# A change to a kernel

A Trainium2 kernel in raw Bass. Each change is traced through the code before it is run; then its result is given, and at the end why.

## The inputs

The reference program's inputs, by name, type and shape:

~~~text
x: float32 [3125, 128]
src: int32 [50000]
dst: int32 [50000]
edge_attr_32: float32 [50000, 32]
L0_gnn_W1: float32 [512, 128]
L0_gnn_b1: float32 [512]
L0_gnn_W2: float32 [128, 512]
L0_gnn_b2: float32 [128]
L1_gnn_epsilon: float32 [1]
L1_gnn_We: float32 [32, 128]
L1_gnn_be: float32 [128]
L1_gnn_W1: float32 [128, 128]
L1_gnn_b1: float32 [128]
L1_gnn_g1: float32 [128]
L1_gnn_beta1: float32 [128]
L1_gnn_W2: float32 [128, 128]
L1_gnn_b2: float32 [128]
L1_gnn_g2: float32 [128]
L1_gnn_beta2: float32 [128]
L2_gnn_W1: float32 [128, 128]
L2_gnn_b1: float32 [128]
L2_gnn_W2: float32 [128, 128]
L2_gnn_b2: float32 [128]
L3_gnn_Mw: float32 [3, 128, 256]
L3_gnn_Mb: float32 [3, 128]
L3_gnn_Uw: float32 [3, 128, 1664]
L3_gnn_Ub: float32 [3, 128]
L3_gnn_bn_g: float32 [3, 128]
L3_gnn_bn_b: float32 [3, 128]
L3_gnn_mix_w: float32 [3, 128, 128]
L3_gnn_mix_b: float32 [3, 128]
L3_gnn_ln_g: float32 [3, 128]
L3_gnn_ln_b: float32 [3, 128]
~~~

## The kernel

This version passes the check below. Parts that the changes do not touch are left out, as marked.

~~~python
from contextlib import ExitStack
import numpy as np
import concourse.bass as bass
from concourse import mybir
F32 = mybir.dt.float32
BF16 = mybir.dt.bfloat16
F16 = mybir.dt.float16
I32 = mybir.dt.int32
ALU = mybir.AluOpType
ACT = mybir.ActivationFunctionType
AX = mybir.AxisListType
RMAX = bass.bass_isa.ReduceOp.max
ds = bass.ds
P = 128
N = 3125
E = 50000
D = 128
NB = -(-N // P)
NP = NB * P
# ... lines 20 to 23 left out
NW = NP // WD
KEYS = NB * WD
LAYERS = 3
GB = 5
NG = NB // GB
# ... lines 29 to 32 left out
CB = 512
NCB = -(-NP // CB)
# ... lines 35 to 37 left out
TC = 4
EC = 9
ET = 3
EG = -(-(-(-E // P)) // EC)
NT = -(-(-(-E // P)) // ET)
EL = -(-E // P) - EC * (EG - 1)
ETURNS = [NB // 3, (EG - 2 - 3 * (NB // 3)) // 3]
assert EG - 2 == 3 * sum(ETURNS) and -(-E // P) <= TC * P
# ... lines 46 to 52 stand in the diff
Q = 4
GT = -(-T // Q)
RING = 4
PAIRS = -(-NB // 2)
FINISHED = {2: 7 * NB, 3: 9 * NB, 4: 11 * NB}
def cols_of(g):
    return range(Q * g, min(T, Q * g + Q))
def loads_before(layer, slot):
# ... lines 61 to 70 left out
WEIGHTS = {
    "L0_W1T": [P, HID], "L0_b1": [P, HC], "L0_W2T": [P, HC, D],
    "L1_W1": [P, D], "L1_W2": [P, D], "L1_cols": [P, 7],
    "L2_W1": [P, D], "L2_W2": [P, D],
# ... lines 75 to 81 left out
def gnn_kernel(nc, ins, out):
    at_part = [nc.dram_tensor(f"at_part{i}", [NB, P, NB * P], BF16, kind="Internal").ap() for i in range(2)]
    a_dram = nc.dram_tensor("a_dram", [NP, D], F32, kind="Internal").ap()
    x3_dram = nc.dram_tensor("x3_dram", [P, NB, D], F32, kind="Internal").ap()
    scan_dram = nc.dram_tensor("scan_dram", [EP + 1, 2 * D], F32, kind="Internal").ap()
    sel_dram = nc.dram_tensor("sel_dram", [P, NP], F32, kind="Internal").ap()
    sums_dram = nc.dram_tensor("sums_dram", [EP + 1, D], F32, kind="Internal").ap()
    with ExitStack() as ctx:
        def sb(name, shape, dt):
            return ctx.enter_context(nc.sbuf_tensor(name, shape, dt))
        def sem(name):
            return ctx.enter_context(nc.semaphore(name))
        psum = ctx.enter_context(nc.psum_tensor("psum", [P, 8 * 512], F32))
        identity = sb("identity", [P, P], F32)
# ... lines 96 to 107 left out
        weights = {name: sb("w_" + name, shape, F32) for name, shape in WEIGHTS.items()}
# ... lines 109 to 119 left out
        stats = sb("stats", [P, NB, 6], F32)
        mv = sb("mv", [P, NB, 2], F32)
        rstd = sb("rstd", [P, NB], F32)
        std = sb("std", [P, NB], F32)
        cstats = sb("cstats", [P, 7, 6], F32)
        cmv = sb("cmv", [P, 2], F32)
        cstd = sb("cstd", [P, 1], F32)
        cscale = sb("cscale", [P, 1], F32)
# ... lines 128 to 133 stand in the diff
        def sbb(name, shape, dt):
            return bctx.enter_context(nc.sbuf_tensor(name, shape, dt))
        line_ones = sbb("line_ones", [P, LT], F32)
        places = sbb("places", [P, LT], F32)
        turn_of = sbb("turn_of", [P, LT], F32)
        upto = sbb("upto", [P, P], F32)
        window_ends = sbb("window_ends", [P, 2], F32)
        lane = sbb("lane", [P, 1], F32)
# ... lines 142 to 176 left out
        sums = sbb("sums", [P, NW], F32)
# ... lines 178 to 184 left out
        row_below = sbb("row_below", [P, NP], F16)
# ... lines 186 to 194 left out
        hs = sb("hs", [P, NB, 6, D], BF16)
        slab = [sb(f"slab{i}", [P, NB * P], BF16) for i in range(3)]
        slab_rest = sb("slab_rest", [P, NB * P], BF16)
        agg = sb("agg", [P, NB, D], F32)
        g = sb("g", [P, NB, D], F32)
        ft = sb("ft", [P, NP], F32)
        ft2 = sb("ft2", [P, NP], F32)
        turned = sb("turned", [P, 2, 4 * D], F32)
# ... lines 203 to 234 left out
        s_dve = sem("s_dve")
# ... lines 236 to 288 left out
        s_hi = sem("s_hi")
        s_r1 = sem("s_r1")
        s_mid = sem("s_mid")
# ... lines 292 to 298 left out
        s_trc = sem("s_trc")
        s_mm = sem("s_mm")
        s_res = sem("s_res")
# ... lines 302 to 309 left out
        s_mixed = sem("s_mixed")
        s_leak = sem("s_leak")
        s_rstd = sem("s_rstd")
        s_leaked = sem("s_leaked")
        s_added = sem("s_added")
        s_norm = sem("s_norm")
        s_hid = sem("s_hid")
        s_hidr = sem("s_hidr")
# ... lines 318 to 323 stand in the diff
        s_merged = sem("s_merged")
        s_y = sem("s_y")
        s_e = sem("s_e")
        s_grp = sem("s_grp")
        s_bu = sem("s_bu")
        s_ab = sem("s_ab")
        s_a_out = sem("s_a_out")
        s_gat = [sem(f"s_gat{i}") for i in range(RING)]
# ... lines 332 to 365 left out
        def bank(i):
            return psum[:, i * 512:(i + 1) * 512]
# ... lines 368 to 377 left out
        def turned_at(b):
            return turned[:, b % 3 // 2, b % 3 % 2 * P:b % 3 % 2 * P + P]
        def beside_edges(eng, c, body, group, normal=None, unroll=False, opening=None):
# ... lines 381 to 416 left out
        def _(sp):
# ... lines 418 to 422 left out
            for name in ONCE:
                sp.dma_start(weights[name][:], ins["in_" + name]).then_inc(s_w, 16)
# ... lines 425 to 613 left out
        def _(dve):
            made = [0]
            def step(ins_):
                made[0] += 1
                ins_.then_inc(s_dve, 1)
                dve.wait_ge(s_dve, made[0])
# ... lines 620 to 666 left out
            for c in range(TC):
                last = V.tensor_scalar(pick[:, c, :], tile_at[:], lane[:, 0:1], float(c * P), ALU.subtract,
# ... lines 669 to 716 left out
            groups_done = [0]
            def by_groups(op):
                for b in range(NB):
                    ins_ = op(b)
                    if b % GB == GB - 1:
                        ins_.then_inc(s_group, 1)
                groups_done[0] += NG
                dve.wait_ge(s_group, groups_done[0])
                dve.sem_inc(s_rows, 1)
            def split(n, source, at):
                for i in range(NG):
                    group = slice(GB * i, GB * i + GB)
                    dve.wait_ge(s_hi, NG * n + (i + 1))
                    V.tensor_tensor(agg[:, group, :], source[:, group, :], hs[:, group, at, :],
                                    ALU.subtract).then_inc(s_r1, 1)
                for i in range(NG):
                    group = slice(GB * i, GB * i + GB)
                    dve.wait_ge(s_mid, NG * n + (i + 1))
                    V.tensor_tensor(hs[:, group, at + 2, :], agg[:, group, :], hs[:, group, at + 1, :],
                                    ALU.subtract).then_inc(s_hs, 1)
                dve.wait_ge(s_hs, NG * n + NG)
# ... lines 738 to 750 left out
            def normal_rows(i, part, n=3):
                now = slice(3 * i, 3 * i + n)
                if part == 3:
                    dve.wait_ge(s_fin, 4 * (3 * i + n) + finished[0])
                    for k in range(n):
                        last = V.bn_aggr(row(mv, 3 * i + k), row(stats, 3 * i + k))
                    last.then_inc(s_ln_stats, 1)
                elif part == 0:
                    dve.wait_ge(s_ln_std, i + 1)
                    V.reciprocal(rstd[:, now], std[:, now]).then_inc(s_ln_rstd, 1)
                    dve.wait_ge(s_ln_rstd, i + 1)
                    for k in range(n):
                        last = V.tensor_scalar(row(x, 3 * i + k), row(agg, 3 * i + k), row(mv, 3 * i + k)[:, 0:1],
                                               rstd[:, ds(3 * i + k, 1)], ALU.subtract, ALU.mult)
                    last.then_inc(s_ln_x, 1)
                elif part == 1:
                    dve.wait_ge(s_ln_hi, i + 1)
                    V.tensor_tensor(agg[:, now, :], x[:, now, :], hs[:, now, 3, :], ALU.subtract).then_inc(s_ln_rest, 1)
                else:
                    dve.wait_ge(s_ln_mid, i + 1)
                    V.tensor_tensor(hs[:, now, 5, :], agg[:, now, :], hs[:, now, 4, :], ALU.subtract).then_inc(s_ln_lo, 1)
# ... lines 772 to 775 left out
            def gather_sums(c, *finish, behind=None, late=0):
                def take(b, slot, turn):
                    dve.wait_ge(s_spmm, NB * c + b + 4)
                    V.tensor_reduce(row(agg, b), bank(slot)[:, 0:3 * D].rearrange("p (s f) -> p f s", s=3),
                                    AX.X, ALU.add).then_inc(s_agg, 1)
                    dve.wait_ge(s_agg, NB * c + b + 4)
                    for j, next_step in enumerate(finish):
                        if j:
                            dve.wait_ge(s_fin, len(finish) * b + (finished[0] + j))
                        next_step(b, row(agg, b)).then_inc(s_fin, 1)
                if c == 0:
                    beside_edges(dve, c, take, edge_chain)
                elif c == 1:
# ... lines 789 to 805 left out
            def layer_norm(source, stds):
                if source is not None:
                    for b in range(NB):
                        last = V.bn_stats(stats[:, b, :], source[:, b, :])
                    step(last)
                for b in range(NB):
                    last = V.bn_aggr(mv[:, b, :], stats[:, b, :])
                last.then_inc(s_rows, 1)
                dve.wait_ge(s_std, stds)
                step(V.reciprocal(rstd[:], std[:]))
            def normalized(target, source):
                return lambda b: V.tensor_scalar(target[:, b, :], source[:, b, :], mv[:, b, 0:1], rstd[:, b:b + 1],
# ... lines 818 to 829 stand in the diff
                    dve.wait_ge(s_mm, base + (b + 1))
                    take(b, bank(4 + b % 2)).then_inc(s_res, 1)
            step(V.tensor_scalar(d_self[:], deg[:], 1.0, None, ALU.add))
            V.tensor_scalar(some[:], deg[:], 0.5, None, ALU.is_ge).then_inc(s_rows, 1)
            cols, rows3 = weights["L1_cols"], weights["rows"]
            dve.wait_ge(s_w, 16 * (1 + len(ONCE)))
            V.tensor_scalar(one_eps[:], cols[:, 6:7], 1.0, None, ALU.add)
            V.tensor_tensor(std[:], end_f[:], deg[:], ALU.subtract)
# ... lines 838 to 841 left out
            step(V.scalar_tensor_tensor(std[:], pk[:], float(T), std[:], ALU.mult, ALU.subtract))
            V.scalar_tensor_tensor(pk[:], std[:], 0.5, pk[:], ALU.is_ge, ALU.mult)
# ... lines 844 to 846 left out
            dve.wait_ge(s_std, 1)
            step(V.tensor_scalar(log4[:], log4[:], 0.25, None, ALU.mult))
            V.reciprocal(inv4[:], log4[:])
            V.reciprocal(rdeg[:], d_self[:])
            step(V.reciprocal(dinv[:], root[:]))
# ... lines 852 to 858 left out
            by_groups(lambda b: V.tensor_scalar(g[:, b, :], x[:, b, :], dinv[:, b:b + 1], None, ALU.mult))
            split(0, g, 0)
            gather_sums(0, plus(g), times(dinv),
                        lambda b, rows: V.tensor_scalar(ft2[:, ds(b * P, P)], iota_p[:], pk[:, ds(b, 1)], None,
                                                        ALU.is_equal))
            dve.sem_inc(s_sel, 1)
            dve.sem_inc(s_rows, 1)
            results(0, NB, lambda b, ps: V.tensor_scalar(g[:, b, :], ps[:, 0:D], dinv[:, b:b + 1], None, ALU.mult))
            dve.wait_ge(s_res, NB)
            dve.sem_inc(s_rows, 1)
            split(1, g, 0)
            gather_sums(1, plus(g),
                        lambda b, rows: V.scalar_tensor_tensor(rows, rows, dinv[:, ds(b, 1)], rows3[:, 0, :],
                                                               ALU.mult, ALU.add),
                        lambda b, rows: V.scalar_tensor_tensor(rows, rows, 0.0, row(x, b), ALU.max, ALU.add),
                        lambda b, rows: V.bn_stats(row(stats, b), rows))
            dve.sem_inc(s_rows, 2)
            dve.wait_ge(s_eends, 16 * NB)
            def result_of(base, r, take):
                dve.wait_ge(s_mm, base + (r + 1))
                take(r, bank(3 + r % 3)[:, P:2 * P]).then_inc(s_res, 1)
                dve.wait_ge(s_res, base + (r + 1))
            def first_hidden(b):
                r = b - 3
                if r >= 0:
                    result_of(NB, r, lambda r, ps: V.tensor_scalar(blk(ft, r), ps, cols[:, 0:1], None, ALU.add))
                    if r % (CB // P) == CB // P - 1 or r == NB - 1:
                        ins_ = chunk_stats(ft, r // (CB // P))
                        if r == NB - 1:
                            step(ins_)
            gather_sums(2, plus(edge_sum),
                        lambda b, rows: V.scalar_tensor_tensor(rows, row(x, b), one_eps[:, 0:1], rows,
                                                               ALU.mult, ALU.add),
                        behind=first_hidden, late=3)
# ... lines 893 to 920 stand in the diff
                if 0 <= r < NB:
                    dve.wait_ge(s_ln_hi, ahead + r + 1)
                    V.tensor_tensor(agg[:, r, :], g[:, r, :], hs[:, r, 3, :], ALU.subtract).then_inc(s_ln_rest, 1)
                r = b - 5
                if 0 <= r < NB:
                    dve.wait_ge(s_ln_mid, ahead + r + 1)
                    V.tensor_tensor(hs[:, r, 5, :], agg[:, r, :], hs[:, r, 4, :], ALU.subtract).then_inc(s_ln_lo, 1)
            gather_sums(3, plus(x), times(rdeg), behind=leaky_and_split, late=5)
            dve.wait_ge(s_ln_lo, ahead + NB)
            dve.sem_inc(s_r1, NG)
            dve.sem_inc(s_hs, NG)
            dve.sem_inc(s_rows, 2)
# ... lines 933 to 939 stand in the diff
                r = b - 4
                if 0 <= r < NB:
                    dve.wait_ge(s_ln_std, ahead + r + 1)
                    step(V.reciprocal(rstd[:, r:r + 1], std[:, r:r + 1]))
                    V.tensor_scalar(x[:, r, :], agg[:, r, :], mv[:, r, 0:1], rstd[:, r:r + 1], ALU.subtract,
                                    ALU.mult).then_inc(s_ln_x, 1)
            gather_sums(4, plus(g), times(rdeg), behind=layer_out, late=4)
            dve.wait_ge(s_ln_x, ahead + 2 * NB)
            dve.sem_inc(s_rows, 3)
            lrows, lcols = weights["L3_rows"], weights["L3_cols"]
            def take_g(l, i):
                dve.wait_ge(s_gm, NG * l + i + 1)
                at = 2048 + 1024 * (i % 2)
                V.tensor_copy(flat(g)[:, GB * D * i:GB * D * (i + 1)], psum[:, at:at + GB * D]).then_inc(s_g, 1)
# ... lines 954 to 965 left out
            for l in range(LAYERS):
# ... lines 967 to 972 left out
                V.tensor_copy(cstats[:, 0, 0:1], dinv[:, 0:1]).then_inc(s_rows, 1)
                V.tensor_tensor(ft[:], flat(g), flat(g), ALU.mult).then_inc(s_rows, 1)
                dve.wait_ge(s_rows, told(2))
                split(2 * l + 4, g, 0)
                split(2 * l + 5, ft[:].rearrange("p (b f) -> p b f", b=NB), 3)
                dve.wait_ge(s_lw, 16 * len(LATER) * l + 16 * len(LATER))
                dve.wait_ge(s_ab, NB * l + NB)
                def both_sums(b, odd):
                    n = NB * l + b
                    dve.wait_ge(s_spmm, n + (NB * 5 + 4))
                    for k in range(2):
                        last = V.tensor_reduce(var_tmp[:, k, :], bank(2 + 2 * odd + k)[:, 0:3 * D].rearrange(
                            "p (s f) -> p f s", s=3), AX.X, ALU.add)
                    last.then_inc(s_agg, 1)
                def variances(b):
# ... lines 988 to 990 left out
                    V.tensor_tensor(var_tmp[:, 1, :], var_tmp[:, 1, :], ft[:, ds(b * D, D)], ALU.add).then_inc(s_var, 1)
# ... lines 992 to 997 left out
                    V.tensor_tensor(var_tmp[:, 3, :], var_tmp[:, 1, :], var_tmp[:, 2, :], ALU.subtract).then_inc(
# ... lines 999 to 1002 left out
                def take_part(b):
                    n = NB * l + b
                    u0 = ft2[:, ds(b * D, D)]
                    ps = bank(7)
                    dve.wait_ge(s_vmm, n + 2)
                    V.tensor_tensor(row(edge_sum, b), row(edge_sum, b), lrows[:, 0, :], ALU.add)
                    V.scalar_tensor_tensor(u0, ps[:, D:2 * D], log4[:, ds(b, 1)], u0, ALU.mult, ALU.add).then_inc(
# ... lines 1010 to 1014 left out
                    V.tensor_tensor(u0, ps[:, 0:D], u0, ALU.add).then_inc(s_take, 1)
                    dve.wait_ge(s_take, 3 * n + 6)
                    V.tensor_tensor(u0, u0, lrows[:, 1, :], ALU.add).then_inc(s_vu, 1)
                def columns(turn, k):
# ... lines 1019 to 1026 left out
                    for j in range(n):
# ... lines 1028 to 1039 left out
                        V.scalar_tensor_tensor(at[:, D:2 * D], before[:, D:2 * D], mark, rows,
                                               ALU.subtract, ALU.min).then_inc(s_run, 1)
# ... lines 1042 to 1066 left out
                for e, (first_op, then_op) in enumerate(((ALU.add, ALU.max), (ALU.add, ALU.min))):
                    last = V.tensor_tensor_scan(carry_t[:, e, 1:P + 1], mask_turn[:, e, :], bank(0)[:, e * P:(e + 1) * P],
# ... lines 1069 to 1086 left out
                for i in range(PAIRS):
                    at = slice(2 * i, min(NB, 2 * i + 2))
                    ps = bank(2 + i % 4).rearrange("p (b s f) -> p b s f", b=2, s=2)[:, 0:at.stop - at.start]
# ... lines 1090 to 1095 left out
                for b in range(NB):
# ... lines 1097 to 1101 left out
                    ps = bank(2 + b % 2)
# ... lines 1103 to 1108 left out
                    if b >= 3 and (b - 3) % (CB // P) == CB // P - 1:
                        dve.wait_ge(s_act, NB * l + (b - 2))
                        last = chunk_stats(flat(edge_sum), (b - 3) // (CB // P))
                dve.wait_ge(s_act, NB * l + NB)
                for i in range((NB - 3) // (CB // P), NCB):
                    last = chunk_stats(flat(edge_sum), i)
# ... lines 1115 to 1133 left out
                for j in range(NCB):
                    at = slice(4 * j, min(NB, 4 * j + 4))
                    rows, ps = agg[:, at, :], bank(j)[:, 0:(at.stop - at.start) * D].rearrange("p (b f) -> p b f", f=D)
# ... lines 1137 to 1141 left out
                for b in range(NB):
                    last = V.bn_aggr(mv[:, b, :], stats[:, b, :])
# ... lines 1144 to 1174 left out
        def _(act):
            A = nc.scalar
# ... lines 1177 to 1189 left out
            with act.Fori(0, NB) as b:
                for h in range(2):
# ... lines 1192 to 1204 left out
                    if h == 0:
# ... lines 1206 to 1208 left out
                        for k in range(2):
                            last = A.activation(below[:, k, :], rows, ACT.Relu, bias=node[:, k, ds(b, 1)], scale=-1.0,
# ... lines 1211 to 1216 left out
            def split(n, source, at, groups=None, between=None):
                for i in range(NG):
                    group = slice(GB * i, GB * i + GB)
                    if groups is not None:
                        act.wait_ge(s_group, groups + (i + 1))
                    A.copy(hs[:, group, at, :], source[:, group, :]).then_inc(s_hi, 1)
                    if between:
                        between()
                for i in range(NG):
                    group = slice(GB * i, GB * i + GB)
                    act.wait_ge(s_r1, NG * n + (i + 1))
                    A.copy(hs[:, group, at + 1, :], agg[:, group, :]).then_inc(s_mid, 1)
                    if between:
                        between()
            def turned_blocks(trs, trcs, mms, width):
                for b in range(NB):
                    act.wait_ge(s_tr, trs + (b + 1))
                    if b >= 2:
                        act.wait_ge(s_mm, mms + (b - 1))
                    A.copy(turned[:, b % 2, 0:width], bank(b % 2)[:, 0:width]).then_inc(s_trc, 1)
            def edge_features(e, slot, use, n):
# ... lines 1238 to 1241 left out
                for q in range(-(-n // ET)):
# ... lines 1243 to 1245 left out
                    A.activation(esum[:, slot, ET * q:ET * q + m, :].rearrange("p j f -> p (j f)"),
                                 bank(5 + q)[:, 0:m * D], ACT.Relu).then_inc(s_ef, 1)
# ... lines 1248 to 1251 left out
            def root_of(rows, target, source, e):
                act.wait_ge(s_rows, rows)
                A.activation(target, source, ACT.Sqrt, bias=eps[:, e:e + 1]).then_inc(s_std, 1)
            act.wait_ge(s_flag, 2)
            act.dma_start(scan_dram[EP:EP + 1, :], far_row[:]).then_inc(s_far, 16)
            act.wait_ge(s_rows, 1)
            A.activation(log4[:], d_self[:], ACT.Ln, bias=ones[:, 0:1])
            A.activation(root[:], d_self[:], ACT.Sqrt).then_inc(s_std, 1)
            split(0, g, 0, groups=0)
            beside_edges(act, 0, None, edge_features)
            cols = weights["L1_cols"]
            for i in range(NB + 1):
                if i < NB:
# ... lines 1265 to 1267 left out
                    A.copy(turned[:, i % 2, 0:D], bank(i % 2)[:, 0:D]).then_inc(s_trc, 1)
                if i >= 1:
                    b = i - 1
                    act.wait_ge(s_hid, b + 1)
                    if b >= 2:
                        act.wait_ge(s_mm, b - 1)
                    for k in range(HC):
                        last = A.activation(hidden[:, b % 2, k, :], bank(2 + b % 2)[:, k * P:(k + 1) * P], ACT.Relu,
                                            bias=weights["L0_b1"][:, k:k + 1])
                    last.then_inc(s_hidr, 1)
            act.wait_ge(s_rows, 4)
            sel_groups = [0]
            def copy_sel():
                i = sel_groups[0]
                if i < NG:
                    act.wait_ge(s_sel_turned, i + 1)
                    at = 1024 * (i % 2)
                    A.copy(ft[:, GB * P * i:GB * P * (i + 1)], psum[:, at:at + GB * P]).then_inc(s_sel_copy, 1)
                sel_groups[0] += 1
            def normal_rows(i, part, n=3):
                now = ds(3 * i, n)
                if part == 0:
                    act.wait_ge(s_ln_stats, i + 1)
                    A.activation(std[:, now], mv[:, now, 1:2].rearrange("p b s -> p (b s)"), ACT.Sqrt,
                                 bias=eps[:, 0:1]).then_inc(s_ln_std, 1)
                    act.wait_ge(s_ln_x, i + 1)
                    A.copy(hs[:, now, 3, :], x[:, now, :]).then_inc(s_ln_hi, 1)
                elif part == 1:
                    act.wait_ge(s_ln_rest, i + 1)
                    A.copy(hs[:, now, 4, :], agg[:, now, :]).then_inc(s_ln_mid, 1)
            split(1, g, 0, between=copy_sel)
            beside_edges(act, 1, None, edge_features, normal_rows)
            act.wait_ge(s_eback, 1)
            A.copy(ecarry[:], bank(7)[:, 0:P]).then_inc(s_ecarry, 1)
            for part in range(2):
                normal_rows(NB // 3, part, 1)
            act.sem_inc(s_std, 1)
            def sel_block(b, slot, turn):
                act.wait_ge(s_prime, 1)
                act.wait_ge(s_spmm, NB * 2 + b + 1)
                A.copy(hidden[:, 0, slot, :], ft[:, ds(b * P, P)]).then_inc(s_sel_now, 1)
            def copy_turned(b, trs, mms):
                act.wait_ge(s_tr, trs + (b + 1))
                if b >= 3:
                    act.wait_ge(s_mm, mms + (b - 2))
                A.copy(turned_at(b), bank(3 + b % 3)[:, 0:P]).then_inc(s_trc, 1)
            act.wait_ge(s_sel_copy, NG)
            for i in range(NB + 2):
                if i < NB:
                    sel_block(i, i % 3, i // 3)
                if i >= 2:
                    copy_turned(i - 2, NB, NB)
            root_of(8, cstd[:], cmv[:, 1:2], 0)
            act.wait_ge(s_rows, 9)
            for i in range(7):
                c = slice(i * 512, min(NP, (i + 1) * 512))
# ... lines 1324 to 1340 stand in the diff
                    A.copy(hs[:, r, 3, :], g[:, r, :]).then_inc(s_ln_hi, 1)
                r = i - 3
                if r >= 0:
                    act.wait_ge(s_ln_rest, ahead + r + 1)
                    A.copy(hs[:, r, 4, :], agg[:, r, :]).then_inc(s_ln_mid, 1)
            act.sem_inc(s_hi, NG)
# ... lines 1347 to 1353 stand in the diff
                    A.activation(std[:, r:r + 1], mv[:, r, 1:2], ACT.Sqrt, bias=eps[:, 0:1]).then_inc(s_ln_std, 1)
            act.sem_inc(s_std, 1)
            def copy_xt(l, i):
                act.wait_ge(s_xt, NG * l + i + 1)
                at = 1024 * (i % 2)
                A.copy(ft2[:, GB * P * i:GB * P * (i + 1)], psum[:, at:at + GB * P]).then_inc(s_xc, 1)
            for i in range(NG):
                copy_xt(0, i)
            for l in range(LAYERS):
                def told(k):
                    return V_LAYER * l + V_X3 + k
                mms = NB * l + MM3
                taken, turns = [0], [0]
                def take_bu():
                    turns[0] += 1
                    while taken[0] < NB and taken[0] * 4 * NG < turns[0] * NB:
                        b = taken[0]
                        act.wait_ge(s_bu, NB * l + (b + 1))
                        A.copy(edge_sum[:, b, :], bank(6 + b % 2)[:, 0:D])
                        A.copy(ft2[:, b * P:(b + 1) * P], bank(6 + b % 2)[:, D:2 * D]).then_inc(s_ab, 1)
                        taken[0] += 1
                act.wait_ge(s_rows, told(1))
                split(2 * l + 4, g, 0, between=take_bu)
                act.wait_ge(s_rows, told(2))
                split(2 * l + 5, ft[:].rearrange("p (b f) -> p b f", b=NB), 3, between=take_bu)
                assert taken[0] == NB
                def deviations(b):
# ... lines 1381 to 1383 left out
                    A.activation(std_now[:], var_now[:], ACT.Sqrt, bias=eps[:, 1:2]).then_inc(s_std_now, 1)
                def var_turned(b):
# ... lines 1386 to 1390 left out
                    A.copy(vturned[:], bank(6)[:, 0:2 * D]).then_inc(s_vturned, 1)
# ... lines 1392 to 1395 left out
                A.copy(carry[:], bank(1)[:, 0:2 * D]).then_inc(s_carry, 1)
                deviations(NB - 1)
                var_turned(NB - 1)
                for i in range(NB + 2):
                    if i < NB:
                        act.wait_ge(s_tr, NB * l + (4 * NB + i + 1))
                        if i >= 2:
                            act.wait_ge(s_mm, mms + (i - 1))
                        A.copy(turned[:, i % 2, 0:2 * D], bank(i % 2)[:, 0:2 * D]).then_inc(s_trc, 1)
                    if i >= 2:
                        b = i - 2
                        act.wait_ge(s_ut, NB * l + (b + 3))
                        A.mul(edge_sum[:, b, :], bank(4 + b % 2)[:, 0:D], float(np.sqrt(np.float32(1.0 / N)))).then_inc(
                            s_act, 1)
                root_of(told(3), cstd[:], cmv[:, 1:2], 0)
                for j in range(NCB):
                    at = slice(4 * j, min(NB, 4 * j + 4))
                    act.wait_ge(s_mixed, NCB * l + j + 1)
                    A.mul(agg[:, at, :], bank(j)[:, 0:(at.stop - at.start) * D].rearrange("p (b f) -> p b f", f=D),
# ... lines 1415 to 1418 left out
                def normalize(i):
                    for b in range(GB * i, GB * i + GB):
                        last = A.activation(agg[:, b, :], agg[:, b, :], ACT.Identity, bias=minus_mean[:, b:b + 1],
                                            scale=rstd[:, b:b + 1])
                    last.then_inc(s_norm, 1)
# ... lines 1424 to 1437 left out
        def _(pe):
            T_ = nc.tensor
# ... lines 1440 to 1448 left out
            def tables(k, lo, hi):
                pe.wait_ge(s_picks, 1)
                for c in range(TC):
                    mm = T_.matmul(bank(4 + k)[:, 0:hi - lo], keys[:, c, :], pick[:, c, lo:hi], start=(c == 0),
                                   stop=(c == TC - 1))
                mm.then_inc(s_keys, 1)
# ... lines 1455 to 1462 left out
            for b in range(NB):
                mm = T_.matmul(bank(0)[:, b:b + 1], row_below[:, b * P:(b + 1) * P], one16[:], start=True, stop=True)
# ... lines 1465 to 1474 left out
            def tiles(m, h, start):
                for j in range(TW):
                    pe.wait_ge(s_prime, 1)
                    pe.wait_ge(s_oh, TW * m + (j + 1))
                    for lo, hi in chunks:
                        mm = T_.matmul(psum[:, 2048 * h + lo:2048 * h + hi], onehot_lane[:, j, :], onehot_key[:, j, lo:hi],
                                       start=(start and j == 0), stop=False, skip_group_check=True)
                    mm.then_inc(s_tile, 1)
            def without_first_part(b, h):
# ... lines 1484 to 1486 left out
                for lo, hi in chunks:
                    mm = T_.matmul(psum[:, 2048 * (1 - h) + lo:2048 * (1 - h) + hi], minus_one[:],
# ... lines 1489 to 1513 left out
            def sums(c, n):
                flag = pe.value_load(overflow[0:1, 0:1], min_val=0, max_val=1)
                def one(b, slot, turn, halves=None):
                    pe.wait_ge(s_slab[slot], 16 * (SLABS[slot] * c + turn) + 16)
                    pe.wait_ge(s_agg, NB * c + b + 1)
                    count_products(pe, [bank(slot)], [3 if c in (2, 4) else 0], slab[slot], range(NB - 1), flag, c, b,
                                   slot, halves)
                def first():
                    one(0, 0, 0, n)
                return one, first
            def count_products(pe, banks, ats, counts, ks, flag, c, b, slot=0, halves=None):
# ... lines 1525 to 1534 left out
                with pe.If(flag > 0):
                    pe.wait_ge(s_prime, 1)
                    pe.wait_ge(s_slab_rest, 16 * (NB * c + b) + 16)
                    for k in range(NB):
                        for ps, at in zip(banks, ats):
                            mm = T_.matmul(ps[:, 0:3 * D], slab_rest[:, k * P:(k + 1) * P],
# ... lines 1541 to 1549 left out
                for ps, at in zip(banks, ats):
                    mm = T_.matmul(ps[:, 0:3 * D], counts[:, k * P:(k + 1) * P],
                                  hs[:, k, at:at + 3, :].rearrange("p s f -> p (s f)"), start=False, stop=True,
                                  skip_group_check=True)
                mm.then_inc(s_spmm, 1)
# ... lines 1555 to 1562 left out
            def turn(b, source, trcs):
                if b >= 2:
                    pe.wait_ge(s_trc, trcs + (b - 1))
                T_.transpose(bank(b % 2)[:, 0:P], source[:, b, :], identity[:]).then_inc(s_tr, 1)
            def turned_products(source, trcs, ress, product):
                for i in range(NB + 1):
                    if i < NB and source is not None:
                        turn(i, source, trcs)
                    if i >= 1:
                        b = i - 1
                        pe.wait_ge(s_trc, trcs + (b + 1))
                        if b >= 2:
                            pe.wait_ge(s_res, ress + (b - 1))
                        product(bank(4 + b % 2), turned[:, b % 2, 0:P]).then_inc(s_mm, 1)
            def with_products(c, one, first, trcs, ress, product):
                for b in range(NB + 2):
                    if b == 0 and first:
                        first()
                    elif b < NB:
                        one(b, b % 3, b // 3)
                    if 1 <= b <= NB:
                        r = b - 1
                        pe.wait_ge(s_fin, FINISHED[c] + 2 * r + 2)
                        if r >= 3:
                            pe.wait_ge(s_res, ress + (r - 2))
                        T_.transpose(bank(3 + r % 3)[:, 0:P], agg[:, r, :], identity[:]).then_inc(s_tr, 1)
                    if b >= 2:
                        r = b - 2
                        pe.wait_ge(s_trc, trcs + (r + 1))
                        product(bank(3 + r % 3)[:, P:2 * P], turned_at(r)).then_inc(s_mm, 1)
            def from_rows(w, width):
                return lambda ps, t: T_.matmul(ps[:, 0:width], t, w, start=True, stop=True, skip_group_check=True)
            pe.wait_ge(s_rows, 1)
            pe.wait_ge(s_w, 16 * (1 + len(ONCE)))
            pe.wait_ge(s_rows, 2)
            pe.wait_ge(s_we3, 16)
            one, first = sums(0, 0)
            beside_edges(pe, 0, one, edge_products, opening=first)
            pe.wait_ge(s_rows, 3)
            for i in range(NB + 2):
                if i < NB:
                    turn(i, agg, 0)
                if 1 <= i <= NB:
                    b = i - 1
                    pe.wait_ge(s_trc, b + 1)
                    if b >= 2:
                        pe.wait_ge(s_hidr, b - 1)
                    for k in range(HC):
                        mm = T_.matmul(bank(2 + b % 2)[:, k * P:(k + 1) * P], weights["L0_W1T"][:, k * P:(k + 1) * P],
                                      turned[:, b % 2, 0:P], start=True, stop=True, skip_group_check=True)
                    mm.then_inc(s_hid, 1)
                if i >= 2:
                    b = i - 2
                    pe.wait_ge(s_hidr, b + 1)
                    if b >= 2:
                        pe.wait_ge(s_res, b - 1)
                    for k in range(HC):
                        mm = T_.matmul(bank(4 + b % 2)[:, 0:D], hidden[:, b % 2, k, :], weights["L0_W2T"][:, k, :],
                                      start=(k == 0), stop=(k == HC - 1))
                    mm.then_inc(s_mm, 1)
            pe.wait_ge(s_sel, 1)
            for i in range(NG):
                if i >= 2:
                    pe.wait_ge(s_sel_copy, i - 1)
                for j in range(GB):
                    at, b = 1024 * (i % 2) + j * P, GB * i + j
                    mm = T_.transpose(psum[:, at:at + P], ft2[:, b * P:(b + 1) * P], identity[:])
                mm.then_inc(s_sel_turned, 1)
            pe.wait_ge(s_sel_copy, NG)
            one, first = sums(1, 1)
# ... lines 1633 to 1635 left out
            T_.transpose(bank(6)[:, 0:P], esum[:, (EG - 1) % 3, EL - 1, :], identity[:]).then_inc(s_etr, 1)
            pe.wait_ge(s_ecarry_t, 1)
            T_.transpose(bank(7)[:, 0:P], ecarry_t[:, 0:P], identity[:]).then_inc(s_eback, 1)
            pe.wait_ge(s_ecarry, 1)
            pe.wait_ge(s_sel_copy, NG)
            pe.wait_ge(s_ln_lo, NB // 3 + 1)
            with_products(2, sums(2, 0)[0], None, NB, NB,
                          lambda ps, t: T_.matmul(ps, weights["L1_W1"][:], t, start=True, stop=True,
                                                  skip_group_check=True))
# ... lines 1645 to 1670 stand in the diff
                        at = 1024 * (i % 2) + j * P
                        mm = T_.transpose(psum[:, at:at + P], x[:, GB * i + j, :], identity[:])
                    mm.then_inc(s_xt, 1)
                def source_part(k):
                    pe.wait_ge(s_xc, NG * l + (k + 1))
                    if k >= 2:
                        pe.wait_ge(s_g, NG * l + (k - 1))
                    for j in range(GB):
                        at, b = 2048 + 1024 * (k % 2) + j * D, GB * k + j
                        mm = T_.matmul(psum[:, at:at + D], ft2[:, b * P:(b + 1) * P], weights["M"][:, 0:D],
                                      start=True, stop=True, skip_group_check=True)
                    mm.then_inc(s_gm, 1)
# ... lines 1683 to 1688 left out
                for b in range(NB):
                    if b >= 2:
                        pe.wait_ge(s_ab, NB * l + (b - 1))
                    T_.matmul(bank(6 + b % 2)[:, 0:2 * D], ft2[:, b * P:(b + 1) * P], weights["M"][:, D:3 * D],
# ... lines 1693 to 1697 left out
                def turn_var(b):
# ... lines 1699 to 1701 left out
                    T_.transpose(bank(6)[:, 0:P], std_now[:], identity[:])
                    T_.transpose(bank(6)[:, P:2 * P], var_now[:], identity[:]).then_inc(s_vtr, 1)
                def var_products(b):
# ... lines 1705 to 1707 left out
                    T_.matmul(bank(7)[:, 0:3 * D], vturned[:, 0:P], weights["U"][:, 2, :], start=True, stop=False)
                    T_.matmul(bank(7)[:, 0:3 * D], vturned[:, P:2 * P], weights["U"][:, 3, :], start=False,
# ... lines 1710 to 1723 left out
                for e in range(2):
                    mm = T_.transpose(bank(0)[:, e * P:(e + 1) * P], final[:, e * D:(e + 1) * D], identity[:])
                mm.then_inc(s_last_turned, 1)
                pe.wait_ge(s_carry_t, l + 1)
                for e in range(2):
                    mm = T_.transpose(bank(1)[:, e * P:(e + 1) * P], carry_t[:, e, 0:P], identity[:])
                mm.then_inc(s_carry_back, 1)
# ... lines 1731 to 1733 left out
                for i in range(PAIRS):
                    if i >= 4:
                        pe.wait_ge(s_own, PAIRS * l + i - 3)
                    for j in range(min(2, NB - 2 * i)):
                        mm = T_.matmul(bank(2 + i % 4)[:, j * 2 * D:(j + 1) * 2 * D], agg[:, 2 * i + j, :], carry[:],
                                       start=True, stop=True, skip_group_check=True)
                    mm.then_inc(s_carry_mm, 1)
# ... lines 1741 to 1744 left out
                for i in range(NB + 2):
                    if i < NB:
                        if i % GB == 0:
                            pe.wait_ge(s_merged, NG * l + (i // GB + 1))
                        if i >= 2:
                            pe.wait_ge(s_trc, trcs + (i - 1))
                        for j in range(2):
                            mm = T_.transpose(bank(i % 2)[:, j * P:(j + 1) * P], ends[:, i, j, :], identity[:])
                        mm.then_inc(s_tr, 1)
                    if 1 <= i <= NB:
                        b = i - 1
                        pe.wait_ge(s_trc, trcs + (b + 1))
                        if b >= 2:
                            pe.wait_ge(s_u, NB * l + (b - 1))
                        for j in range(2):
                            mm = T_.matmul(bank(2 + b % 2)[:, 0:3 * D], turned[:, b % 2, j * P:(j + 1) * P],
                                          weights["U"][:, j, :], start=(j == 0), stop=(j == 1))
                        mm.then_inc(s_mm, 1)
                    if i >= 2:
# ... lines 1764 to 1767 left out
                        T_.transpose(bank(4 + b % 2)[:, 0:P], u_row[:, b % 2, :], identity[:]).then_inc(s_ut, 1)
                pe.wait_ge(s_rows, told(4))
# ... lines 1770 to 1802 left out
        at = attr.reshape(AE, P, T)[:, :, j::ET].transpose(0, 2, 1)
# ... lines 1804 to 1855 left out
~~~

## The check

Each version is built for the chip and then run in the instruction-level simulator with its race detector on. The run must end, and the outputs must be finite and agree with the reference within bounds. A version can fail by a data race, a semaphore race, a deadlock, NaN or inf, wrong values, a read of memory that it has not written, or a refusal by the build. The simulator fills memory that was never written with NaN and refuses most reads of bytes that still belong to an earlier tile.

## Change 1, to the kernel above

~~~diff
--- before.py
+++ after.py
@@ -46,7 +46,8 @@
 EP0 = 3 * EC
 V_X3, V_LAYER = 18, 5
 S_X3, S_LAYER = 6, 2
-MM3 = 5 * NB + 7
+MM3 = 4 * NB + 2 * NCB
+EARLY = 2 * GB
 CALLS = 5
 T = -(-E // P)
 EP = P * T
@@ -128,6 +129,7 @@
         cshift = sb("cshift", [P, 1], F32)
         mix_now = sb("mix_now", [P, D], F32)
         minus_mean = sb("minus_mean", [P, NB], F32)
+        centre = sb("centre", [P, 1], F32)
         eps = sb("eps", [P, 2], F32)
         one_eps = sb("one_eps", [P, 1], F32)
         bctx = ExitStack()
@@ -318,6 +320,11 @@
         s_rows = sem("s_rows")
         s_group = sem("s_group")
         s_std = sem("s_std")
+        s_second = sem("s_second")
+        s_early_mv = sem("s_early_mv")
+        s_early_std = sem("s_early_std")
+        s_early_rstd = sem("s_early_rstd")
+        s_early_x = sem("s_early_x")
         s_x3 = sem("s_x3")
         s_lm = sem("s_lm")
         s_lw = sem("s_lw")
@@ -818,12 +825,17 @@
                                                  ALU.subtract, ALU.mult)
             def chunk_stats(source, i):
                 return V.bn_stats(cstats[:, i, :], source[:, i * CB:min(N, (i + 1) * CB)])
-            def batch_norm(gamma, beta, stds):
+            def batch_norm(gamma, beta, stds, bias=None):
                 V.bn_aggr(cmv[:], cstats[:].rearrange("p a b -> p (a b)")).then_inc(s_rows, 1)
+                mean = cmv[:, 0:1]
+                if bias is not None:
+                    step(V.tensor_tensor(centre[:], mean, bias, ALU.add))
+                    step(V.tensor_tensor(centre[:], centre[:], bias, ALU.subtract))
+                    mean = centre[:]
                 dve.wait_ge(s_std, stds)
                 step(V.reciprocal(cscale[:], cstd[:]))
                 step(V.tensor_tensor(cscale[:], cscale[:], gamma, ALU.mult))
-                step(V.tensor_tensor(cshift[:], cmv[:, 0:1], cscale[:], ALU.mult))
+                step(V.tensor_tensor(cshift[:], mean, cscale[:], ALU.mult))
                 V.tensor_tensor(cshift[:], beta, cshift[:], ALU.subtract).then_inc(s_rows, 1)
             def results(base, n, take):
                 for b in range(n):
@@ -893,28 +905,48 @@
             dve.sem_inc(s_rows, 1)
             batch_norm(cols[:, 1:2], cols[:, 2:3], 3)
             for i in range(NCB):
-                c = slice(i * CB, min(NP, (i + 1) * CB))
                 dve.wait_ge(s_mm, 2 * NB + i + 1)
-                V.tensor_scalar(ft2[:, c], bank(4 + i % 2)[:, 0:c.stop - c.start], cols[:, 3:4], None,
-                                ALU.add).then_inc(s_res, 1)
-                dve.wait_ge(s_res, 2 * NB + i + 1)
-                last = chunk_stats(ft2, i)
+                V.bn_stats(cstats[:, i, :], bank(i)[:, 0:min(N, (i + 1) * CB) - i * CB]).then_inc(s_res, 1)
+            dve.wait_ge(s_res, 2 * NB + NCB)
+            batch_norm(cols[:, 4:5], cols[:, 5:6], 4, bias=cols[:, 3:4])
+            for i in range(NCB):
+                at = slice(4 * i, min(NB, 4 * i + 4))
+                ps = bank((i + 7) % 8)[:, 0:(at.stop - at.start) * D].rearrange("p (b f) -> p b f", f=D)
+                dve.wait_ge(s_mm, 2 * NB + NCB + i + 1)
+                V.tensor_tensor(agg[:, at, :], ps, x[:, at, :], ALU.add).then_inc(s_res, 1)
+                dve.wait_ge(s_res, 2 * NB + NCB + i + 1)
+                for b in range(at.start, at.stop):
+                    last = V.bn_stats(stats[:, b, :], agg[:, b, :])
+                if i == 2:
+                    step(last)
+                    for b in range(EARLY):
+                        last = V.bn_aggr(mv[:, b, :], stats[:, b, :])
+                    last.then_inc(s_early_mv, 1)
+                elif i == 3:
+                    dve.wait_ge(s_early_std, 1)
+                    step(V.reciprocal(rstd[:, 0:EARLY], std[:, 0:EARLY]))
+                    V.scalar_tensor_tensor(minus_mean[:, 0:EARLY], mv[:, 0:EARLY, 0], -1.0, rstd[:, 0:EARLY],
+                                           ALU.mult, ALU.mult).then_inc(s_early_rstd, 1)
             step(last)
-            batch_norm(cols[:, 4:5], cols[:, 5:6], 4)
-            for b in range(NB):
-                dve.wait_ge(s_mm, 2 * NB + NCB + b + 1)
-                V.tensor_tensor(agg[:, b, :], bank(4 + b % 2)[:, 0:D], x[:, b, :], ALU.add).then_inc(s_res, 1)
-                dve.wait_ge(s_res, 2 * NB + NCB + b + 1)
-                last = V.bn_stats(stats[:, b, :], agg[:, b, :])
-            step(last)
-            layer_norm(None, 5)
-            by_groups(normalized(x, agg))
+            for b in range(EARLY, NB):
+                last = V.bn_aggr(mv[:, b, :], stats[:, b, :])
+            last.then_inc(s_rows, 1)
+            dve.wait_ge(s_std, 5)
+            step(V.reciprocal(rstd[:, EARLY:NB], std[:, EARLY:NB]))
+            for b in range(EARLY, NB):
+                last = normalized(x, agg)(b)
+                if b % GB == GB - 1:
+                    last.then_inc(s_group, 1)
+            groups_done[0] += NG - EARLY // GB
+            dve.wait_ge(s_group, groups_done[0])
+            dve.wait_ge(s_early_x, EARLY // GB)
+            dve.sem_inc(s_rows, 1)
             split(2, x, 0)
             ahead = NB // 3 + 1
             def leaky_and_split(b):
                 r = b - 3
                 if 0 <= r < NB:
-                    result_of(3 * NB + NCB, r, lambda r, ps: V.tensor_tensor(g[:, r, :], ps, rows3[:, 1, :], ALU.add))
+                    result_of(2 * NB + 2 * NCB, r, lambda r, ps: V.tensor_tensor(g[:, r, :], ps, rows3[:, 1, :], ALU.add))
                     V.scalar_tensor_tensor(g[:, r, :], g[:, r, :], 0.01, g[:, r, :], ALU.mult, ALU.max).then_inc(
                         s_ln_x, 1)
                 r = b - 4
@@ -933,7 +965,7 @@
             def layer_out(b):
                 r = b - 3
                 if 0 <= r < NB:
-                    result_of(4 * NB + NCB, r, lambda r, ps: V.tensor_tensor(agg[:, r, :], ps, rows3[:, 2, :], ALU.add))
+                    result_of(3 * NB + 2 * NCB, r, lambda r, ps: V.tensor_tensor(agg[:, r, :], ps, rows3[:, 2, :], ALU.add))
                     step(V.tensor_tensor(agg[:, r, :], agg[:, r, :], x[:, r, :], ALU.add))
                     step(V.bn_stats(stats[:, r, :], agg[:, r, :]))
                     V.bn_aggr(mv[:, r, :], stats[:, r, :]).then_inc(s_ln_stats, 1)
@@ -1324,17 +1356,34 @@
                 A.activation(ft[:, c], ft[:, c], ACT.Relu, bias=cshift[:, 0:1], scale=cscale[:, 0:1]).then_inc(s_z, 1)
             root_of(10, cstd[:], cmv[:, 1:2], 0)
             act.wait_ge(s_rows, 11)
-            for b in range(NB):
-                if b >= 2:
-                    act.wait_ge(s_mm, 2 * NB + 7 + b - 1)
-                A.activation(turned[:, b % 2, 0:D], ft2[:, b * P:(b + 1) * P], ACT.Relu, bias=cshift[:, 0:1],
-                             scale=cscale[:, 0:1]).then_inc(s_trc, 1)
-            root_of(12, std[:], mv[:, :, 1], 0)
-            split(2, x, 0, groups=NG)
+            for i in range(NCB):
+                c = slice(i * CB, min(NP, (i + 1) * CB))
+                A.activation(ft2[:, c], bank(i)[:, 0:c.stop - c.start], ACT.Relu, bias=cshift[:, 0:1],
+                             scale=cscale[:, 0:1]).then_inc(s_second, 1)
+            act.wait_ge(s_early_mv, 1)
+            A.activation(std[:, 0:EARLY], mv[:, 0:EARLY, 1], ACT.Sqrt, bias=eps[:, 0:1]).then_inc(s_early_std, 1)
+            act.wait_ge(s_early_rstd, 1)
+            for b in range(EARLY):
+                last = A.activation(x[:, b, :], agg[:, b, :], ACT.Identity, bias=minus_mean[:, b:b + 1],
+                                    scale=rstd[:, b:b + 1])
+                if b % GB == GB - 1:
+                    last.then_inc(s_early_x, 1)
+            root_of(12, std[:, EARLY:NB], mv[:, EARLY:NB, 1], 0)
+            for i in range(NG):
+                group = slice(GB * i, GB * i + GB)
+                if GB * i < EARLY:
+                    act.wait_ge(s_early_x, i + 1)
+                else:
+                    act.wait_ge(s_group, NG + i - EARLY // GB + 1)
+                A.copy(hs[:, group, 0, :], x[:, group, :]).then_inc(s_hi, 1)
+            for i in range(NG):
+                group = slice(GB * i, GB * i + GB)
+                act.wait_ge(s_r1, 2 * NG + i + 1)
+                A.copy(hs[:, group, 1, :], agg[:, group, :]).then_inc(s_mid, 1)
             ahead = NB // 3 + 1
             for i in range(NB + 3):
                 if i < NB:
-                    copy_turned(i, 2 * NB, 3 * NB + NCB)
+                    copy_turned(i, 2 * NB, 2 * NB + 2 * NCB)
                 r = i - 2
                 if 0 <= r < NB:
                     act.wait_ge(s_ln_x, ahead + r + 1)
@@ -1347,7 +1396,7 @@
             act.sem_inc(s_mid, NG)
             for i in range(NB + 2):
                 if i < NB:
-                    copy_turned(i, 3 * NB, 4 * NB + NCB)
+                    copy_turned(i, 3 * NB, 3 * NB + 2 * NCB)
                 r = i - 2
                 if r >= 0:
                     act.wait_ge(s_ln_stats, ahead + r + 1)
@@ -1645,26 +1694,28 @@
             for i in range(7):
                 c = slice(i * 512, min(NP, (i + 1) * 512))
                 pe.wait_ge(s_z, i + 1)
-                if i >= 2:
-                    pe.wait_ge(s_res, 2 * NB + i - 1)
-                T_.matmul(bank(4 + i % 2)[:, 0:c.stop - c.start], weights["L1_W2"][:], ft[:, c], start=True,
+                T_.matmul(bank(i)[:, 0:c.stop - c.start], weights["L1_W2"][:], ft[:, c], start=True,
                          stop=True).then_inc(s_mm, 1)
-            pe.wait_ge(s_rows, 11)
-            turned_products(None, 2 * NB, 2 * NB + 7, lambda ps, t: T_.transpose(ps[:, 0:P], t, identity[:]))
-            with_products(3, *sums(3, 2), 3 * NB, 3 * NB + NCB, from_rows(weights["L2_W1"][:], D))
-            with_products(4, *sums(4, 3), 4 * NB, 4 * NB + NCB, from_rows(weights["L2_W2"][:], D))
+            for i in range(NCB):
+                pe.wait_ge(s_second, i + 1)
+                for b in range(4 * i, min(NB, 4 * i + 4)):
+                    mm = T_.transpose(bank((i + 7) % 8)[:, (b - 4 * i) * P:(b - 4 * i + 1) * P], ft2[:, b * P:(b + 1) * P],
+                                      identity[:])
+                mm.then_inc(s_mm, 1)
+            with_products(3, *sums(3, 2), 2 * NB, 2 * NB + 2 * NCB, from_rows(weights["L2_W1"][:], D))
+            with_products(4, *sums(4, 3), 3 * NB, 3 * NB + 2 * NCB, from_rows(weights["L2_W2"][:], D))
             for l in range(LAYERS):
                 def told(k):
                     return V_LAYER * l + V_X3 + k
                 pe.wait_ge(s_lm, 16 * l + 16)
-                trcs = NB * l + 5 * NB
+                trcs = NB * l + 4 * NB
                 def turn_x(i):
                     if l:
                         pe.wait_ge(s_grp, NG * l + (i + 1))
                     else:
                         pe.wait_ge(s_ln_x, NB // 3 + 1 + NB + GB * (i + 1))
                     if l == 0 and i == 1:
-                        pe.wait_ge(s_res, 5 * NB + NCB)
+                        pe.wait_ge(s_res, 4 * NB + 2 * NCB)
                     if i >= 2:
                         pe.wait_ge(s_xc, NG * l + (i - 1))
                     for j in range(GB):
~~~

### Trace

1. The diff, hunk by hunk.
 - Constants: `MM3` becomes 4*25 + 2*7 = 114 (was 132); `EARLY` = 10.
 - New SBUF `centre` [P, 1]; five new semaphores.
 - `batch_norm` gains `bias`; touches `cmv`, `centre`, `cshift`, `s_rows`, `s_dve`.
 - DVE second linear: `bn_stats` straight from banks 0..6; residual add from banks 7, 0..5; early layer norm of rows 0..9; remaining rows on `s_group`; `result_of` bases 64 and 89.
 - ACT: `ft2` from banks 0..6 with `s_second`; early `std` and `x`; `split(2, ...)` written out; `copy_turned` bases.
 - PE: matmuls to `bank(i)`, transposes to `bank((i + 7) % 8)`, new bases for `s_trc`, `s_res`.

2. Counts. `s_mm`: 25 (layer 0) + 25 (call 2) = 50, then 7 matmul increments = 57, 7 transpose groups = 64, calls 3 and 4 give 89 and 114 = `MM3`. `s_res` follows: 50, 57, 64, 89, 114, and `turn_x` waits for `4 * NB + 2 * NCB` = 114. `s_trc` loses the 25 increments of the old relu loop: 50 before call 3, 75 before call 4, 100 before the layers, matching `2 * NB`, `3 * NB` and `NB * l + 4 * NB`. `s_tr` is untouched, because the removed transposes raised `s_mm`. `s_rows` still gets 10, 11 from `batch_norm`, 12 from the late `bn_aggr`, 13 from the `sem_inc`. The counts agree.

3. PE matmuls no longer wait on `s_res`. Could bank i still be read by an earlier user? Each waits `s_z, i + 1`, raised by ACT after `s_rows` 9. DVE raises 9 at the end of the first `batch_norm`, after call 2's reductions (banks 0 to 2, waited by `s_agg`) and `result_of` reads (banks 3 to 5, waited by `s_res`). ACT's own copies of banks 3 to 5 were awaited by PE through `s_trc`. Bank 6's readers are partly left out, but PE's wait on `s_ecarry` comes after the transpose there was consumed through `ecarry_t`. Seven matmuls use seven distinct banks, so no reuse wait is needed. Closed.

4. The new `bn_stats` reads. Trip 0: `s_mm` 51, bank 0, 512 columns. Trip 3: `s_mm` 54, bank 3, 512 columns. Trip 6: `s_mm` 57, bank 6, 3125 - 3072 = 53 columns of the 128 written. VectorE may read PSUM. `dve.wait_ge(s_res, 2 * NB + NCB)` = 57 then covers all seven writes of `cstats` before `bn_aggr`. Closed.

5. `batch_norm(..., 4, bias=cols[:, 3:4])`. The order on DVE is:
 `V.bn_aggr(cmv[:], ...).then_inc(s_rows, 1)`
 `step(V.tensor_tensor(centre[:], mean, bias, ALU.add))` with `mean = cmv[:, 0:1]`.
 Is anything between the write of `cmv` and this read? `bn_aggr` raises `s_rows`, and DVE does not wait on it. `step` places its wait after the instruction that it wraps, so it orders `centre` with the next operation, not `cmv` with this one. The preceding wait, `s_res` 57, is before `bn_aggr`.
 Previously the first read of `cmv` on DVE was the `cshift` product, behind `dve.wait_ge(s_std, stds)`. ACT raises `s_std` only after `root_of(10, ...)` has waited for the `s_rows` increment of `bn_aggr`, so that wait ordered the write with the read. The new read stands in front of the `s_std` wait.
 The Trainium skill's VectorE page states that the pipeline DRAIN does not make a same-engine read-after-write safe: with no semaphore between two consecutive VectorE operations, a following operation read stale data. Here `tensor_tensor` directly follows `bn_aggr` and reads the [P, 1] column it produced. Nothing orders them.
 Does the first call escape? `batch_norm(cols[:, 1:2], cols[:, 2:3], 3)` has `bias` None and still reads `cmv` after `s_std` 3. Only the second call has the fault.

6. Would the check treat program order on one engine as enough? The printed code waits at such places: `layer_norm` uses `step(last)` between `bn_stats` and `bn_aggr`; `result_of` waits on `s_res` before the next DVE use of its result; `layer_out` wraps its residual add and its `bn_stats` in `step`. Even the new ACT loop waits `s_early_x` before ACT reads an `x` group that ACT wrote. All these waits are needed only if same-engine order does not order data. The missing one is therefore a race that the detector can see on every schedule.

7. The algebra of `bias`: normalising y + b with mean m + b equals normalising y with mean m, and `centre` is m up to rounding. ACT applies `scale * y + cshift` to the raw bank. The values are right if `cmv` is read after its write.

8. Banks of the transposes. Trip 0: `s_second` 1, bank 7, four blocks. Trip 1: `s_second` 2, bank 0, already read by ACT in trip 0 and by DVE before `s_rows` 11. Trip 6: bank 5, one block. PE writes bank i - 1 while ACT may be at bank i + 1 or beyond, and DVE reads only a bank whose `s_mm` group is complete. No two engines meet in a bank.

9. Early rows. At i = 2 the `stats` of rows 0..11 exist and `step(last)` orders `bn_aggr` of rows 0..9. ACT waits `s_early_mv` for `mv`; DVE waits `s_early_std` before `reciprocal`, which is stepped before `minus_mean`; ACT waits `s_early_rstd`. ACT's writes of `x` rows 0..9 come after DVE's residual reads of them, ordered by ACT's waits on `s_early_mv` and `s_early_rstd`. At i = 6 `last` is again a `bn_stats`, so `step(last)` covers all rows. Closed.

10. The written-out split. Groups 0, 1 wait `s_early_x` 1, 2. Groups 2, 3, 4 wait `s_group` 6, 7, 8; DVE raises 5 earlier and 3 here. `s_hi` comes after `root_of(12, ...)`, hence after `step(last)`. DVE overwrites `agg` only after `s_hi` and after its wait for `s_early_x` 2, so ACT's early reads are done. Closed.

11. Later users of `s_group`, if any, stand in left-out lines; the printed ones agree. `centre` costs one [P, 1] column, so space is no concern.

12. The counters, banks and early rows hold. One fault remains, certain on every schedule: DVE's read of `cmv[:, 0:1]` for `centre` right after `bn_aggr` writes it, with no wait between. Stale values could follow, but the race on SBUF is met first. The forecast is a data race.

Verdict before the run: it fails with a data race (chance of passing: 8 in 100).

### Result

The version failed with a data race.

~~~text
RaceCondition: Single-core race (core 0)
READ(cmv) without proper synchronization with prior op WRITE(cmv) which is DVE instruction #1952, but this READ is only synchronized with DVE instructions through #1951.
Prior Instruction I-4831 : DVE BNStatsAggregate wait:S[s_res]>=57 out=[dt.float32@cmv_set:[[2, 128], [1, 2]]] in=[dt.float32@cstats_set:[[42, 128], [1, 42]]]  update:S[s_rows]++1
Current Instruction I-4832 : DVE TensorTensor out=[dt.float32@centre_set:[[1, 128], [1, 1]]] in=[dt.float32@cmv_set:[[2, 128], [1, 1]], dt.float32@w_L1_cols_set+3:[[7, 128], [1, 1]]] op=AluOpType.add  update:S[s_dve]++1
~~~

## Trying a fix

Step 5 of the trace found this fault: instruction #1952 (I-4831) is the `bn_aggr` that writes `cmv`, and I-4832 is the first `centre` step, covered only through #1951. Moving the `s_std` wait ahead of it supplies the missing order for every reader of `cmv` in `batch_norm`.

~~~diff
--- before.py
+++ after.py
@@ -829,9 +829,9 @@
                 V.bn_aggr(cmv[:], cstats[:].rearrange("p a b -> p (a b)")).then_inc(s_rows, 1)
                 mean = cmv[:, 0:1]
+                dve.wait_ge(s_std, stds)
                 if bias is not None:
                     step(V.tensor_tensor(centre[:], mean, bias, ALU.add))
                     step(V.tensor_tensor(centre[:], centre[:], bias, ALU.subtract))
                     mean = centre[:]
-                dve.wait_ge(s_std, stds)
                 step(V.reciprocal(cscale[:], cstd[:]))
                 step(V.tensor_tensor(cscale[:], cscale[:], gamma, ALU.mult))
~~~

ACT raises `s_std` to 4 only after `root_of(10, ...)` has waited for the increment of `bn_aggr`, so the moved wait orders the write of `cmv` before the read. ACT needs nothing from `centre`, so no cycle arises, and no count or allocation changes. The remaining risk is a second fault among the new banks, the early rows or left-out lines; their printed waits and counts agree, so a pass is likely. Chance of passing: 86 in 100.

The patched version passed the check.

The run confirms that the moved wait closes the race and that no second fault shows in the simulator; the patched version was not run on a chip. It cures the fault and gives up a possible overlap of the two `centre` steps with ScalarE's `root_of(10, ...)`. The forecast's "ACT needs nothing from `centre`" is false: `act.wait_ge(s_rows, 11)` waits for `cshift`, computed from it. No cycle arises because the increment of `s_std` to 4 depends on `bn_aggr` and not on `centre`.

## Why change 1 failed

The deciding rule is that program order on VectorE alone does not order a read after a write. It comes from the message and from the Trainium skill's VectorE page, which reports stale reads measured on trn2 for consecutive operations with no semaphore. A chip could therefore be harmed too; this pair on a chip is not run. Before the change, the wait on `s_std` stood ahead of the first VectorE read of `cmv` and protected it.

The trace in hindsight. Step 5 decided it, naming the exact pair and the missing wait; step 6 gave the reason the checker would object. Recounted, `MM3` 114, `s_res` 50, 57, 64, 89, 114, `s_group` waits 6, 7, 8, and 53 of 128 columns in bank 6 all hold. The freedom of bank 6 in step 3 rested partly on left-out lines. The patched version passes with only the one wait moved, so the simulator finds no fault in that place, the bank order of step 8 or the early rows of step 9; for a chip that stays open. The trace named no second fault.

To carry over. When a change inserts a same-engine read of a fresh result ahead of a cross-engine wait, check whether that later wait was what ordered the result, and whether a helper such as `step` waits before or only after its own instruction.
